# A change to a kernel

A Trainium2 kernel in raw Bass. Each change is traced through the code before it is run; then its result is given, and at the end why.

## The reference

~~~python
import numpy as np
import jax
import jax.numpy as jnp
def _softmax(x, axis=-1):
    return jax.nn.softmax(x, axis=axis)
def _gelu(x):
    return jax.nn.gelu(x, approximate=True)
def _silu(x):
    return jax.nn.silu(x)
def _sigmoid(x):
    return jax.nn.sigmoid(x)
def _layernorm(x, axis=-1, eps=1e-05):
    m = jnp.mean(x, axis=axis, keepdims=True)
    v = jnp.var(x, axis=axis, keepdims=True)
    return (x - m) / jnp.sqrt(v + eps)
def _scatter_add(tgt, idx, src, axis=0):
    return tgt.at[idx].add(src)
def _segment_sum(src, seg, n):
    return jax.ops.segment_sum(src, seg, n)
kernel_name = 'mk_pixart_resid_d1_seqx_r4_b0005e'
def setup_inputs(seed: int=0):
    np.random.seed(seed)
    _w = jnp.asarray
    def _rec_inputs():
        import jax
        import jax.numpy as jnp
        _rk = jax.random.key(seed)
        x = -0.0002928 + 1 * jax.random.normal(jax.random.fold_in(_rk, 1), (16, 128, 512), jnp.float32)
        _lenS = 128 - jax.random.randint(jax.random.fold_in(_rk, 7), (16,), 0, max(1, 128 // 4) + 1, jnp.int32)
        _lenS2 = 128 - jax.random.randint(jax.random.fold_in(_rk, 8), (16,), 0, max(1, 128 // 4) + 1, jnp.int32)
        _ctx_2048P = jax.random.normal(jax.random.fold_in(_rk, 11), (16, 16, 512), jnp.float32)
        _ctx_2048c = jax.random.dirichlet(jax.random.fold_in(_rk, 511), 0.3 * jnp.ones((16,), jnp.float32), (16, 128))
        _ctx_2048t = jnp.einsum('bsk,bkd->bsd', _ctx_2048c, _ctx_2048P)
        _ctx_2048t = _ctx_2048t * jax.lax.rsqrt(jnp.mean(jnp.square(_ctx_2048t)) + 1e-12) * 0.953939
        ctx_2048 = -1.39393e-06 + 0.999914 * (_ctx_2048t + 0.3 * jax.random.normal(jax.random.fold_in(_rk, 611), (16, 128, 512), jnp.float32))
        itok_B_779_1933 = jax.random.randint(jax.random.fold_in(_rk, 12), (16,), 779, 1934, jnp.int32)
        return (x, ctx_2048, itok_B_779_1933)
    x, ctx_2048, itok_B_779_1933 = _rec_inputs()
    def _L0_xcond_setup():
        import jax, jax.numpy as jnp
        import numpy as np
        NUM_HEADS = 8
        HEAD_DIM = 64
        AVG_K_LENGTH = 20
        SCALE = 1.0 / (HEAD_DIM ** 0.5 * float(np.log(AVG_K_LENGTH)))
        key = jax.random.key(seed)
        k1, k2, k3, k4 = jax.random.split(key, 4)
        B, HD, LQ, LK = (4, NUM_HEADS * HEAD_DIM, 512, 512)
        q = jax.random.normal(k1, (B, HD, LQ), dtype=jnp.float32)
        k = jax.random.normal(k2, (B, HD, LK), dtype=jnp.float32)
        v = jax.random.normal(k3, (B, HD, LK), dtype=jnp.float32)
        k_length = jax.random.randint(k4, (B,), 128, LK + 1, dtype=jnp.int32)
        return {'q': q, 'k': k, 'v': v, 'k_length': k_length}
    _L0_xcond_all = _L0_xcond_setup()
    _L0_xcond_in = {k: v for k, v in _L0_xcond_all.items() if k in ()}
    del _L0_xcond_all
    def _L0_ffn_setup():
        import jax, jax.numpy as jnp
        import numpy as np
        NUM_ACT = 2
        key = jax.random.key(seed)
        k1, k2, k3, k4, k5 = jax.random.split(key, 5)
        B, S, D, I, E = (4, 128, 512, 1024, 8)
        x = jax.random.normal(k1, (B, S, D), dtype=jnp.float32)
        gate_w = jax.random.normal(k2, (E, D), dtype=jnp.float32) * 0.02
        w1 = jax.random.normal(k3, (E, I, D), dtype=jnp.float32) * 0.02
        w2 = jax.random.normal(k4, (E, D, I), dtype=jnp.float32) * 0.02
        w3 = jax.random.normal(k5, (E, I, D), dtype=jnp.float32) * 0.02
        return {'x': x, 'gate_w': gate_w, 'w1': w1, 'w2': w2, 'w3': w3}
    _L0_ffn_all = _L0_ffn_setup()
    _L0_ffn_in = {k: v for k, v in _L0_ffn_all.items() if k in ('gate_w', 'w1', 'w2', 'w3')}
    del _L0_ffn_all
    return {'x': x, 'ctx_2048': ctx_2048, 'itok_B_779_1933': itok_B_779_1933, 'L0_ffn_gate_w': _L0_ffn_in['gate_w'], 'L0_ffn_w1': _L0_ffn_in['w1'], 'L0_ffn_w2': _L0_ffn_in['w2'], 'L0_ffn_w3': _L0_ffn_in['w3']}
def reference(x, ctx_2048, itok_B_779_1933, L0_ffn_gate_w, L0_ffn_w1, L0_ffn_w2, L0_ffn_w3):
    import jax
    import jax.numpy as jnp
    def _L0_xcond_ref(q, k, v, k_length):
        import jax, jax.numpy as jnp
        import numpy as np
        NUM_HEADS = 8
        HEAD_DIM = 64
        AVG_K_LENGTH = 20
        SCALE = 1.0 / (HEAD_DIM ** 0.5 * float(np.log(AVG_K_LENGTH)))
        b, hd, lq = q.shape
        lk = k.shape[-1]
        d = hd // NUM_HEADS
        qh = q.reshape(b, NUM_HEADS, d, lq)
        kh = k.reshape(b, NUM_HEADS, d, lk)
        vh = v.reshape(b, NUM_HEADS, d, lk)
        s = SCALE * jnp.log(k_length.astype(jnp.float32))[:, None, None, None]
        attn = jnp.einsum('bhdq,bhdk->bhqk', qh, kh)
        attn = jax.nn.softmax(s * attn, axis=-1)
        out = jnp.einsum('bhqk,bhdk->bhdq', attn, vh)
        return out.reshape(b, hd, lq)
    def _L0_ffn_ref(x, gate_w, w1, w2, w3):
        import jax, jax.numpy as jnp
        import numpy as np
        NUM_ACT = 2
        B, S, D = x.shape
        xt = x.reshape(-1, D)
        scores = jnp.einsum('ti,ei->te', xt, gate_w)
        probs = jax.nn.softmax(scores, axis=-1)
        expert_weights, expert_indices = jax.lax.top_k(probs, NUM_ACT)
        expert_weights = expert_weights / expert_weights.sum(axis=-1, keepdims=True)
        x1 = jax.nn.silu(jnp.einsum('ti,eoi->teo', xt, w1))
        x3 = jnp.einsum('ti,eoi->teo', xt, w3)
        expert_outs_all = jnp.einsum('teo,eio->tei', x1 * x3, w2)
        sel = jnp.take_along_axis(expert_outs_all, expert_indices[:, :, None], axis=1)
        out = jnp.einsum('tai,ta->ti', sel, expert_weights)
        return out.reshape(B, S, D)
    x = x + _L0_xcond_ref(_layernorm(x, axis=-1), ctx_2048, ctx_2048, itok_B_779_1933)
    x = x + _L0_ffn_ref(_layernorm(x, axis=-1), L0_ffn_gate_w, L0_ffn_w1, L0_ffn_w2, L0_ffn_w3)
    return x
_drawn_inputs = setup_inputs
def setup_inputs(seed=0):
    import zlib
    import numpy as np
    out = dict(_drawn_inputs(seed))
    spreads = {}
    factors = {}
    for name, (base, spread) in spreads.items():
        noise = np.random.default_rng([zlib.crc32(name.encode()), seed]).standard_normal(out[name].shape)
        drawn = base * np.exp(spread * noise) if base else spread * noise
        out[name] = jnp.asarray(drawn.astype(out[name].dtype))
    for name, factor in factors.items():
        out[name] = (out[name] * factor).astype(out[name].dtype)
    return out
~~~

## The kernel

This version passes the check below. Parts that the changes do not touch are left out, as marked.

~~~python
from contextlib import ExitStack
import numpy as np
import concourse.bass as bass
from concourse import mybir
ALU = mybir.AluOpType
ACT = mybir.ActivationFunctionType
F32 = mybir.dt.float32
BF16 = mybir.dt.bfloat16
I32 = mybir.dt.int32
U32 = mybir.dt.uint32
AX_X = mybir.AxisListType.X
P = 128
LOOP_FIRST, LOOP_LAST = 2, 6
LEAD = 4
ENGINE_STEPS = {"prep": 10, "keys": 4, "z": 4, "route_a": 6, "route_b": 5}
class Batch:
    def __init__(self, pair, parity, low, high):
        self.pair, self.parity = pair, parity
        self.low, self.high = low, high
    @property
    def n(self):
        return self.pair * 2 + self.parity
    def plus(self, k):
        p = self.parity + k
        return Batch(self.pair + p // 2, p % 2, self.low + k, self.high + k)
    def within(self, first, last):
        inside = first <= self.low and self.high <= last
        assert inside or self.high < first or self.low > last
        return inside
class Steps:
    def __init__(self, wait, sem, index, each):
        self.wait, self.sem, self.index, self.each, self.done = wait, sem, index, each, 0
    def step(self, instruction):
        self.done += 1
        instruction.then_inc(self.sem, 1)
        self.wait(self.sem, self.index * self.each + self.done)
    def end(self):
        assert self.done == self.each, (self.done, self.each)
def build(nc, x, ctx_kv, lengths, wpack, gate_t, out):
    B, HD, L = x.shape
    LK = ctx_kv.shape[2]
    H = 8
    DH = HD // H
    E, _, WLEN = wpack.shape
    D = L
    I = WLEN // (3 * D // P)
    KD, KI = D // P, I // P
    assert WLEN == KD * I * 2 + KI * D and HD == P and L == LK == 512
    SCALE = 1.0 / (64 ** 0.5 * float(np.log(20)))
    EPS = 1e-5
    TOK = B * P
    REG = TOK + P
    T = (2 * TOK + E * (P - 1)) // P
    SURE = 2 * TOK // P
    CH = 1024
    NCH = WLEN // CH
    CH2 = 2 * CH
    NCH2 = WLEN // CH2
    KROWS, MROW = 6 * DH, 6 * DH
    pd = nc.dram_tensor("parts_dram", [B, 2, P, 6, L], BF16, kind="Internal").ap()
    zs = nc.dram_tensor("slots_dram", [E * REG, D], F32, kind="Internal").ap()
    ys = nc.dram_tensor("expert_out_dram", [T * P, D], F32, kind="Internal").ap()
    sums_dram = nc.dram_tensor("sums_dram", [B, H, L], F32, kind="Internal").ap()
    recips_dram = nc.dram_tensor("recips_dram", [B, H, L], F32, kind="Internal").ap()
    maxima_dram = nc.dram_tensor("maxima_dram", [B, 2, H * L], BF16, kind="Internal").ap()
    with ExitStack() as cx:
        def sb(name, shape, dt):
            return cx.enter_context(nc.sbuf_tensor(name, shape, dt))
        def pb(name, shape, dt=F32):
            return cx.enter_context(nc.psum_tensor(name, shape, dt))
        def sem(name):
            return cx.enter_context(nc.semaphore(name))
        xres = sb("xres", [P, B, L], F32)
        W = sb("W", [P, 2 * 2 * WLEN], BF16)
# ... lines 75 to 84 left out
        U = sb("U", [P, 11264], F32)
# ... lines 86 to 90 left out
        cv = sb("cv", [P, LK], F32)
# ... lines 92 to 125 left out
        idx = sb("idx", [P, 2, 2], I32)
        tio_i = sb("tio_i", [P, T + 1], I32)
        tio = sb("tio", [P, 2, T + 1], F32)
        tile_at = sb("tile_at", [P, B], F32)
        upto = sb("upto", [P, E, E], F32)
        tab = sb("tab", [P, 4, T + 1], I32)
        etab = sb("etab", [P, 2, E], I32)
        fidx = sb("fidx", [P, B, 2], I32)
        gexp = sb("gexp", [P, B], F32)
        gate = sb("gate", [P, 2, B], F32)
        small = U[:, 8192:9216]
        t3 = U[:, 7168:7168 + T * (E - 1)].rearrange("p (t e) -> p t e", e=E - 1)
        c3 = U[:, 7680:7680 + 2 * B * E].rearrange("p (n e) -> p n e", e=E)
        k3 = U[:, 7936:7936 + E * B].rearrange("p (e k) -> p e k", k=B)
        tiles, cum, tbase, base, delta, zero_rows = (small[:, n * E:(n + 1) * E] for n in range(6))
        expt, row_t = small[:, 128:128 + T], small[:, 192:192 + T]
        at_base = small[:, 256:256 + 2 * B]
        hb = U[:, 0:1024].bitcast(BF16).rearrange("p (n s i) -> p n s i", n=2, s=2)
        xrow = stage[:, 0, :].rearrange("p (b d) -> p b d", b=2)
        xb = stage[:, 1, 0:512].bitcast(BF16).rearrange("p (s d) -> p s d", s=2)
        xT = U[:, 1024:2048].bitcast(BF16).rearrange("p (b s k t) -> p b s k t", b=2, s=2, k=KD)
        act_g = U[:, 2048:3072]
        hbuf = U[:, 3072:4096]
        hT = U[:, 4096:6144].bitcast(BF16).rearrange("p (b n s k t) -> p b n s k t", b=2, n=2, s=2, k=KI // 2)
# ... lines 150 to 157 left out
        names = """setup numbered consts rows_set gate_in len_in ln_ready sb_ready table_chain
            prep_steps keys_steps first_keys z_steps route_a_steps route_b_steps queries_out keys_out
            sums_out rec_out m_out den_in rec_in m_in cv_in p1_ready p1_used scores_ready exp_done pv_done
            og_ready vt_ps vt_ready u_ready us_ready r_ready t_ready x1_ready x1_kept zt_ps zt_ready
            gate_ready gate_used mask_ready rank_ready rank_used idx_ready rec_ready st1_steps
            st2_steps st1_ready st2_ready prep_done z_ready mt_ready m_steps m_ready chunk_steps
            chunk2_steps w_ready tab_ready zero_out tiles_done x_hi x_lo up_ready silu_done h_ready
            h_hi h_lo yb_ready pool_held dve_held sp_held gexp_ready comb_steps comb_done out_done
            attn_done routed cnt_ready zero_ready tables_done cv_zero table_prep""".split()
        S = {n: sem(n) for n in names}
        loads = [sem(f"loads{i}") for i in range(2)]
        st_in = [[sem(f"stack{i}{j}") for j in range(2)] for i in range(2)]
        slots_out = [sem(f"slots_out{i}") for i in range(2)]
        w_in = [sem(f"w_in{i}") for i in range(2)]
        w2_in = [sem(f"w2_in{i}") for i in range(2)]
        xrow_in = [sem(f"xrow_in{i}") for i in range(2)]
        xt_in = [sem(f"xt_in{i}") for i in range(2)]
        ht_in = [sem(f"ht_in{i}") for i in range(2)]
        y_out = [sem(f"y_out{i}") for i in range(2)]
        g_in = [sem(f"g_in{i}") for i in range(4)]
        def slots(engine, body):
            for b in range(-3, 2 * LOOP_FIRST):
                body(Batch(b // 2, b % 2, b, b))
            with engine.Fori(LOOP_FIRST, LOOP_LAST) as i:
                for par in range(2):
                    body(Batch(i, par, 2 * LOOP_FIRST + par, 2 * LOOP_LAST - 2 + par))
            for b in range(2 * LOOP_LAST, B + 2):
                body(Batch(b // 2, b % 2, b, b))
        N_CONST = 10
        block = cx.enter_context(nc.Block())
        @block.sync
        def _(sp):
            sp.dma_start(len_i[:, :], lengths.partition_broadcast(P)).then_inc(S["len_in"], 16)
            sp.dma_start(gw[:, :, :], gate_t.rearrange("(k p) e -> p k e", p=P)).then_inc(S["gate_in"], 16)
            def reload(b, half_h):
                heads = slice(4 * half_h, 4 * half_h + 4)
                for n, stacked in enumerate((qs, ks)):
                    sp.dma_start(stacked[0:KROWS, b.parity, heads, :],
                                 pd[bass.ds(b.n, 1), n, 4 * DH * half_h:4 * DH * (half_h + 1)].rearrange(
                                     "o (h d) c q -> (o d c) h q", h=4)).then_inc(st_in[b.parity][half_h], 16)
            def store_parts(b, n):
                dst = pd[bass.ds(b.n, 1), n].rearrange("o p c q -> (o p) c q")
                src = parts[:, b.parity]
                for first, count, part in ((0, 3, 0), (3, 2, 1), (5, 1, 2)):
                    values = src[:, 0:count, :] if n == 0 else \
                        src[:, 3 + part:4 + part, :].to_broadcast([P, count, L])
                    sp.dma_start(dst[:, first:first + count, :], values).then_inc(S[("queries_out", "keys_out")[n]], 16)
            def slot(b):
# ... lines 206 to 231 left out
                if ahead2:
                    sp.wait_ge(S["prep_done"], b.n + 3)
                    sp.nop().then_inc(S["sp_held"], 1)
                    store_parts(pbt, 0)
                    sp.wait_ge(S["keys_out"], b.n * 48 + 144)
                    sp.nop().then_inc(S["sp_held"], 1)
                    sp.wait_ge(S["queries_out"], b.n * 48 + 144)
                    sp.nop().then_inc(S["sp_held"], 1)
                    if b.within(0, B - 1):
                        sp.wait_ge(S["scores_ready"], b.n * 32 + 16)
# ... lines 242 to 246 left out
                if behind:
                    sp.wait_ge(S["rec_out"], b.n * 16)
                    sp.nop().then_inc(S["sp_held"], 1)
                    if b.within(2, B):
                        sp.wait_ge(S["r_ready"], b.n - 1)
# ... lines 252 to 261 left out
                if pbt.within(0, B - 1):
                    if nb.within(0, B - 1):
                        sp.wait_ge(S["vt_ps"], b.n + 2)
                    sp.dma_start(cv[:, :], ctx_kv[bass.ds(pbt.n, 1)].rearrange("o p q -> p (o q)")) \
                        .then_inc(S["cv_in"], 16)
            slots(sp, slot)
            sp.wait_ge(S["cv_zero"], 1)
            sp.wait_ge(S["zero_ready"], 1)
            for e in range(0, E, 2):
                r = sp.value_load(etab[0:1, 0, e:e + 1], min_val=0, max_val=E * REG - P)
                sp.dma_start(zs[bass.ds(r, P), :], cv[:, :]).then_inc(S["zero_out"], 16)
            sp.wait_ge(S["zero_out"], 16 * E)
            for i in range(2):
                sp.wait_ge(slots_out[i], 32 * (B // 2))
            sp.wait_ge(S["tab_ready"], 1)
            def load_row(t, par):
                r = sp.value_load(tab[0:1, 0, bass.ds(t, 1)], min_val=0, max_val=E * REG - P)
                sp.dma_start(xrow[:, par, :], zs[bass.ds(r, P), :]).then_inc(xrow_in[par], 16)
            def turn_x(t, par, first=False):
                sp.wait_ge(S["x_lo"], t + 1)
                if not first:
                    sp.wait_ge(S["up_ready"], t * 2 - 2)
                sp.nop().then_inc(S["sp_held"], 1)
                sp.dma_start_transpose(xT[:, par].rearrange("p s k t -> p (s k) t"),
                                       xb[:, :, :].rearrange("p s d -> p (s d)")).then_inc(xt_in[par], 16)
            def turn_h(t, par, first=False):
                for n in range(2):
                    sp.wait_ge(S["h_lo"], t * 2 + n + 1)
                    if not first and n == 0:
                        sp.nop().then_inc(S["sp_held"], 1)
                        sp.wait_ge(S["tiles_done"], t)
                    sp.nop().then_inc(S["sp_held"], 1)
                    sp.dma_start_transpose(hT[:, par, n].rearrange("p s k t -> p (s k) t"),
                                           hb[:, n].rearrange("p s i -> p (s i)")).then_inc(ht_in[n], 16)
            def store_tile(t, par):
                sp.wait_ge(S["yb_ready"], t + 1)
                sp.dma_start(ys[bass.ds(t * P, P), :], yb[:, par, :]).then_inc(y_out[par], 16)
            def step(t, par, first=False, x=True, row=True):
                turn_h(t, par, first)
                if x:
                    turn_x(t + 2, par)
                if row:
                    load_row(t + 4, par)
                if not first:
                    store_tile(t - 1, 1 - par)
            for t in range(2):
                load_row(t, t)
            for t in range(2):
                turn_x(t, t, first=True)
                load_row(t + 2, t)
            step(0, 0, first=True)
            with sp.Fori(0, (T - 5) // 2) as i:
                step(i * 2 + 1, 1)
# ... lines 315 to 320 left out
            with sp.Fori(0, B) as b:
                sp.wait_ge(S["comb_done"], b + 1)
                sp.dma_start(out[bass.ds(b, 1)].rearrange("o p d -> p o d"), xres[:, bass.ds(b, 1), :]) \
                    .then_inc(S["out_done"], 16)
            sp.wait_ge(S["out_done"], 16 * B)
        @block.gpsimd
        def _(pool):
            g = nc.gpsimd
            def hold(semaphore, value):
                pool.wait_ge(semaphore, value)
                g.nop().then_inc(S["pool_held"], 1)
            c = S["consts"]
            g.memset(mhalf[:, :], -0.5).then_inc(c, 1)
            g.memset(zero[:, :], 0.0).then_inc(c, 1)
            hold(c, 2)
            def constants():
# ... lines 337 to 358 left out
                hold(c, N_CONST)
            def high_low(steps, dst_hi, dst_lo, src, tmp=None, moving=False):
                if moving:
                    steps.step(g.tensor_tensor(dst_hi, src, zero[:, :].to_broadcast(src.shape), ALU.add))
                else:
                    steps.step(g.tensor_scalar(dst_hi, src, 1.0, 0.0, ALU.mult, ALU.add))
                steps.step(g.tensor_tensor(tmp if tmp is not None else dst_lo, src, dst_hi, ALU.subtract))
            def split_chunk(n, n_pair, par):
                steps = Steps(hold, S["chunk_steps"], n, 2)
                hold(w_in[par], n_pair * 16 + 16)
                col = n * CH
                high_low(steps, W[:, bass.ds(col, CH)], W[:, bass.ds(col + WLEN, CH)], stage[:, par, :], moving=True)
                steps.end()
            def slot(b):
# ... lines 373 to 395 left out
                if b.within(1, 1):
                    for n in range(2):
                        pool.dma_start(stage[:, n, :], wpack[0, :, n * CH:(n + 1) * CH]).then_inc(w_in[n], 16)
                if b.within(2, 1 + NCH):
                    n = b.n - 2
# ... lines 401 to 404 left out
                    if b.within(1 + NCH, 1 + NCH):
                        g.nop().then_inc(S["w_ready"], 1)
                pv2 = b.plus(-2)
                if pv2.within(0, B - 1):
                    hold(S["idx_ready"], b.n - 1)
                    for a in range(2):
                        pool.indirect_dma_start(
                            out=zs[:, :], out_offset=bass.IndirectOffsetOnAxis(ap=idx[:, b.parity, a:a + 1], axis=0),
                            in_=z[:, b.parity, :], in_offset=None).then_inc(slots_out[b.parity], 16)
                lb = b.plus(3)
                if lb.within(1, 1):
# ... lines 416 to 419 left out
                    if lb.within(2, B - 1):
                        hold(S["keys_out"], b.n * 48 + 96)
                    pt = parts[:, lb.parity]
                    high_low(st, pt[:, 3, :], None, cin[:, lb.parity, :], rest[:, :])
                    high_low(st, pt[:, 4, :], pt[:, 5, :], rest[:, :])
                    st.end()
                pv = b.plus(-1)
                if pv.within(0, B - 1):
                    hold(S["t_ready"], b.n)
                    if pv.within(1, B - 1):
                        hold(S["x1_kept"], b.n - 1)
                    xr = xres[:, bass.ds(pv.n, 1), :].rearrange("p o q -> p (o q)")
                    g.tensor_tensor(x1[:, :], xr, tb[:, :], ALU.add).then_inc(S["x1_ready"], 1)
                    hold(S["st2_ready"], b.n)
                    st = Steps(hold, S["z_steps"], pv.n, ENGINE_STEPS["z"])
                    if pv.within(2, B - 1):
                        hold(S["zt_ps"], b.n - 2)
                        hold(slots_out[pv.parity], pv.pair * 32)
                    st.step(g.tensor_scalar(zsc[:, 0:1], mv2[:, 1:2], EPS, 1.0, ALU.add, ALU.mult))
                    st.step(g.tensor_tensor(zsc[:, 1:2], zsc[:, 0:1], mhalf[:, :], ALU.pow))
                    st.step(g.tensor_scalar(zsc[:, 2:3], mv2[:, 0:1], -1.0, 0.0, ALU.mult, ALU.add))
                    st.step(g.tensor_scalar(z[:, pv.parity, :], x1[:, :], zsc[:, 2:3], zsc[:, 1:2], ALU.add, ALU.mult))
# ... lines 442 to 444 left out
            def expert(e, e_par):
                def load(ch):
                    pool.dma_start(stage2[:, ch % 2, :], wpack[bass.ds(e, 1), :, ch * CH2:(ch + 1) * CH2].rearrange(
                        "o p c -> p (o c)")).then_inc(w2_in[ch % 2], 16)
                for ch in range(2):
                    load(ch)
                for ch in range(NCH2):
                    steps = Steps(hold, S["chunk2_steps"], (e - 1) * NCH2 + ch, 2)
                    hold(w2_in[ch % 2], (e - 1) * (8 * NCH2) + (16 * (ch // 2) + 16))
                    col = e_par * half + ch * CH2
                    high_low(steps, W[:, col:col + CH2], W[:, col + WLEN:col + WLEN + CH2], stage2[:, ch % 2, :])
                    steps.end()
                    if ch + 2 < NCH2:
                        load(ch + 2)
                g.nop().then_inc(S["w_ready"], 1)
            hold(S["attn_done"], 1)
            hold(S["tables_done"], 1)
            hold(xrow_in[0], 16)
            expert(1, 1)
            with pool.Fori(1, E // 2) as i:
                for par in range(2):
                    e = i * 2 + par
                    last = pool.value_load(etab[0:1, 1, bass.ds(e - 2, 1)], min_val=1, max_val=T + 1)
                    hold(S["tiles_done"], last)
                    expert(e, par)
            hold(y_out[0], 16 * ((T + 1) // 2))
            hold(y_out[1], 16 * (T // 2))
            def gather(b, r):
                for a in range(2):
                    pool.indirect_dma_start(
                        out=gb[:, r, a, :], out_offset=None, in_=ys[:, :],
                        in_offset=bass.IndirectOffsetOnAxis(ap=fidx[:, b, a:a + 1], axis=0)) \
                        .then_inc(g_in[r], 16)
# ... lines 478 to 482 left out
        def _(act):
            s = nc.scalar
            act.wait_ge(S["len_in"], 16)
            s.activation(len_f[:, :], len_i[:, :], ACT.Copy).then_inc(S["ln_ready"], 1)
            act.wait_ge(S["ln_ready"], 1)
            s.activation(sb_col[:, :], len_f[:, :], ACT.Ln).then_inc(S["ln_ready"], 1)
            def slot(b):
                nb, pv, pv2 = b.plus(1), b.plus(-1), b.plus(-2)
                full, behind = b.within(0, B - 1), pv.within(0, B - 1)
                if b.within(-2, -2):
                    act.wait_ge(S["rows_set"], 3)
                    s.activation(ks[MROW:MROW + 2], ks[MROW:MROW + 2], ACT.Copy, bias=1.0).then_inc(S["rows_set"], 1)
                def exps(w, us_):
                    if not full:
                        return
                    for u in us_:
                        j, kk = u // 2, u % 2
                        if u == 0 and (w >= 2 or b.within(1, B - 1)):
                            act.wait_ge(S["pv_done"], b.n * 4 + (w - 1))
                        act.wait_ge(S["scores_ready"], b.n * 32 + (8 * w + u + 1))
                        s.activation(probs[:, w % 2, j, kk, :], sc[u % 2][:, :], ACT.Exp) \
                            .then_inc(S["exp_done"], 1)
                def take_out(bb, gr):
                    act.wait_ge(S["pv_done"], bb.n * 4 + 2 * gr + 2)
                    if bb.within(1, B - 1):
                        act.wait_ge(S["u_ready"], bb.n)
                        act.wait_ge(S["sums_out"], bb.n * 32)
                    s.activation(og[:, gr, :], ob[:, :], ACT.Copy).then_inc(S["og_ready"], 1)
                exps(0, range(0, 3))
                if pv2.within(0, B - 1):
                    act.wait_ge(S["zt_ps"], b.n - 1)
                    if b.within(3, B + 1):
                        act.wait_ge(S["gate_ready"], b.n - 2)
                    s.activation(zt[:, :, :].rearrange("p k t -> p (k t)"), misc[:, :], ACT.Copy) \
                        .then_inc(S["zt_ready"], 1)
# ... lines 518 to 521 left out
                if nb.within(0, B - 1):
                    act.wait_ge(S["vt_ps"], b.n + 2)
                    s.activation(vt[:, nb.parity, :, :, 0:DH], misc[:, :].rearrange("p (k h d) -> p k h d", k=4, h=H),
                                 ACT.Copy).then_inc(S["vt_ready"], 1)
                exps(1, range(0, 4))
                if pv.within(0, B - 1):
                    act.wait_ge(S["u_ready"], b.n)
                    if pv.within(1, B - 1):
                        act.wait_ge(S["t_ready"], b.n - 1)
                    s.activation(us[:, :], misc[:, :], ACT.Copy).then_inc(S["us_ready"], 1)
                exps(1, range(4, 8))
# ... lines 533 to 537 left out
                if behind:
                    act.wait_ge(S["x1_ready"], b.n)
                    s.activation(xres[:, bass.ds(pv.n, 1), :].rearrange("p o q -> p (o q)"), x1[:, :], ACT.Copy) \
                        .then_inc(S["x1_kept"], 1)
                exps(3, range(5, 8))
            slots(act, slot)
            act.wait_ge(S["routed"], 1)
            s.activation(gexp[:, :], gexp[:, :], ACT.Exp).then_inc(S["gexp_ready"], 1)
            act.wait_ge(S["cv_zero"], 1)
            act.wait_ge(S["zero_ready"], 1)
            for e in range(1, E, 2):
                r = act.value_load(etab[0:1, 0, e:e + 1], min_val=0, max_val=E * REG - P)
                act.dma_start(zs[bass.ds(r, P), :], cv[:, :]).then_inc(S["zero_out"], 16)
            s.activation(len_f[:, 0:1], zero[:, :], ACT.Silu).then_inc(S["table_prep"], 1)
            def x_high(t, par, first=False):
                act.wait_ge(xrow_in[par], (t - par) * 8 + 16)
                if not first:
                    act.wait_ge(xt_in[1 - par], (t - 1 - (1 - par)) * 8 + 16)
                s.activation(xb[:, 0, :], xrow[:, par, :], ACT.Copy).then_inc(S["x_hi"], 1)
            def tile(t, par, first=False, x=True):
                if not first:
                    act.wait_ge(S["h_ready"], t * 2)
                for n in range(2):
                    act.wait_ge(S["up_ready"], t * 2 + n + 1)
                    s.activation(act_g[:, n * 512:(n + 1) * 512], up[n][0], ACT.Silu).then_inc(S["silu_done"], 1)
                if x:
                    x_high(t + 2, par)
# ... lines 565 to 573 left out
        def _(dve):
            v = nc.vector
            dve.wait_ge(S["ln_ready"], 2)
            v.tensor_scalar(sb_col[:, :], sb_col[:, :], SCALE, None, ALU.mult).then_inc(S["sb_ready"], 1)
            def number():
                dve.wait_ge(S["consts"], N_CONST)
# ... lines 580 to 590 left out
            def set_rows():
                v.memset(mask_sum[:, :], 0.0).then_inc(S["rows_set"], 1)
                v.memset(ks[96:128], 0.0).then_inc(S["rows_set"], 1)
                v.memset(qs[96:128], 0.0).then_inc(S["rows_set"], 1)
                dve.wait_ge(S["rows_set"], 3)
            def slot(b):
                nb, pv, pv2, ahead2 = b.plus(1), b.plus(-1), b.plus(-2), b.plus(2)
                def maxima(ks_):
                    for i in ks_:
                        k = (i + LEAD) % 16
                        bb = nb if i + LEAD < 16 else ahead2
                        if not bb.within(0, B - 1):
                            continue
                        if k == 0 and bb.within(2, B - 1):
                            dve.wait_ge(S["mt_ready"], bb.n - 1)
                        dve.wait_ge(S["p1_ready"], bb.n * 16 + (k + 1))
                        v.tensor_reduce(nm[:, bb.parity, 2 * k:2 * k + 2],
                                        p1[k % 2][:, :].rearrange("p (c k) -> p c k", c=2), AX_X, ALU.max,
                                        negate=True).then_inc(S["p1_used"], 1)
                routes = pv2.within(0, B - 1)
                maxima(range(0, 2))
                if routes:
                    a_steps = Steps(dve.wait_ge, S["route_a_steps"], pv2.n, ENGINE_STEPS["route_a"])
                    dve.wait_ge(S["gate_ready"], b.n - 1)
                    two = experts2[:, bass.ds(pv2.n, 1), :].rearrange("p o a -> p (o a)")
                    v.nop().then_inc(S["dve_held"], 1)
                    a_steps.step(v.max(sorted8[:, :], misc[:, 0:E]))
                    v.nop().then_inc(S["dve_held"], 1)
# ... lines 619 to 659 left out
                if routes:
                    row = rows[:, bass.ds(pv2.n, 1), :].rearrange("p o a -> p (o a)")
                    b_steps.step(v.tensor_reduce(row, place[:, 0:2, :], AX_X, ALU.add))
                    if b.within(4, B + 1):
                        dve.wait_ge(slots_out[pv2.parity], pv2.pair * 32)
                    v.nop().then_inc(S["dve_held"], 1)
                    b_steps.step(v.tensor_copy(idx[:, b.parity, :], row))
                    b_steps.end()
# ... lines 668 to 690 left out
                if pv.within(0, B - 1):
# ... lines 692 to 695 left out
                    if ahead2.within(0, B - 1):
                        dve.wait_ge(S["prep_done"], b.n + 3)
                    v.tensor_tensor(tb[:, :], misc[:, :], us[:, :], ALU.mult).then_inc(S["t_ready"], 1)
                maxima(range(13, 15))
                if b.within(-2, -2):
                    number()
                if pv.within(0, B - 1):
# ... lines 703 to 707 left out
                    dve.wait_ge(S["st2_steps"], b.n)
                    if pv.within(1, B - 1):
                        dve.wait_ge(S["z_ready"], b.n - 1)
                    v.nop().then_inc(S["dve_held"], 1)
                    v.bn_aggr(mv2[:, :], st2[:, :]).then_inc(S["st2_ready"], 1)
                maxima(range(15, 16))
                if b.within(B, B):
                    v.memset(cv[:, :], 0.0).then_inc(S["cv_zero"], 1)
            slots(dve, slot)
            st = Steps(dve.wait_ge, S["table_chain"], 1, 7)
            link = st.step
            dve.wait_ge(S["pv_done"], 4 * B)
            link(v.tensor_tensor(gexp[:, :].unsqueeze(2), scores2[:, :, 1:2], scores2[:, :, 0:1], ALU.subtract))
            v.nop().then_inc(S["routed"], 1)
            chosen = experts2[:, :, :].rearrange("p b a -> p (b a)").unsqueeze(2)
            link(v.tensor_tensor(c3, numbers[:, :].unsqueeze(1).to_broadcast([P, 2 * B, E]),
                                 chosen.to_broadcast([P, 2 * B, E]), ALU.is_equal))
            dve.wait_ge(S["cnt_ready"], 1)
            cnt = misc[:, 0:E]
            link(v.tensor_tensor(zero_rows, cnt, first_rows[:, :], ALU.add))
            link(v.tensor_copy(etab[:, 0, :], zero_rows))
            v.nop().then_inc(S["zero_ready"], 1)
            link(v.tensor_tensor(k3, cnt.unsqueeze(2).to_broadcast([P, E, B]),
                                 tile_at[:, :].unsqueeze(1).to_broadcast([P, E, B]), ALU.is_gt))
            link(v.tensor_reduce(tiles, k3, AX_X, ALU.add))
            link(v.tensor_tensor(upto[:, :, :], upto[:, :, :], tiles.unsqueeze(1).to_broadcast([P, E, E]), ALU.mult))
            link(v.tensor_reduce(cum, upto[:, :, :], AX_X, ALU.add))
            link(v.tensor_scalar(etab[:, 1, :], cum, 1.0, None, ALU.add))
# ... lines 736 to 746 left out
            link(v.tensor_scalar(tab[:, 3, :], tio[:, 0, :], cum[:, E - 1:E], None, ALU.is_le))
            v.nop().then_inc(S["tab_ready"], 1)
            link(v.tensor_tensor(tbase, cum, tiles, ALU.subtract))
            link(v.scalar_tensor_tensor(base, tbase, -float(P), first_rows[:, :], ALU.mult, ALU.add))
            link(v.tensor_tensor(c3, c3, base.unsqueeze(1).to_broadcast([P, 2 * B, E]), ALU.mult))
            link(v.tensor_reduce(at_base, c3, AX_X, ALU.add))
            link(v.tensor_tensor(fidx[:, :, :], rows[:, :, :],
                                 at_base.rearrange("p (b a) -> p b a", a=2), ALU.subtract))
            v.nop().then_inc(S["tables_done"], 1)
            dve.wait_ge(S["gexp_ready"], 1)
            link(v.tensor_scalar(gate[:, 1, :], gexp[:, :], 1.0, None, ALU.add))
            link(v.reciprocal(gate[:, 0, :], gate[:, 1, :]))
            link(v.tensor_tensor(gate[:, 1, :], gexp[:, :], gate[:, 0, :], ALU.mult))
            def take_y(t, par, early=False):
                dve.wait_ge(S["tiles_done"], t + 2)
                if not early:
                    dve.wait_ge(y_out[par], (t - par) * 8)
                v.tensor_copy(yb[:, par, :], ob[:, :]).then_inc(S["yb_ready"], 1)
            def x_low(t, par):
                dve.wait_ge(S["x_hi"], t + 1)
                v.tensor_tensor(xb[:, 1, :], xrow[:, par, :], xb[:, 0, :], ALU.subtract).then_inc(S["x_lo"], 1)
            def tile(t, par, first=False, early=False, x=True):
                for n in range(2):
                    half_h = hbuf[:, n * 512:(n + 1) * 512]
                    dve.wait_ge(S["silu_done"], t * 2 + n + 1)
                    if not first:
                        dve.wait_ge(S["h_lo"], t * 2 + n - 1)
                    v.tensor_tensor(half_h, up[n][1], act_g[:, n * 512:(n + 1) * 512], ALU.mult) \
                        .then_inc(S["h_ready"], 1)
                    dve.wait_ge(S["h_ready"], t * 2 + n + 1)
                    if not first:
                        dve.wait_ge(ht_in[n], t * 16)
                    v.tensor_copy(hb[:, n, 0, :], half_h).then_inc(S["h_hi"], 1)
                    dve.wait_ge(S["h_hi"], t * 2 + n + 1)
                    v.tensor_tensor(hb[:, n, 1, :], half_h, hb[:, n, 0, :], ALU.subtract).then_inc(S["h_lo"], 1)
                if x:
                    x_low(t + 2, par)
# ... lines 784 to 795 left out
            take_y(T - 1, 0)
            v.nop().then_inc(S["comb_steps"], 1)
            with dve.Fori(0, B // 4) as i:
                for r in range(4):
# ... lines 800 to 802 left out
                    v.scalar_tensor_tensor(xr, gb[:, r, 0, :], gate[:, 0, bass.ds(b, 1)], xr, ALU.mult, ALU.add) \
                        .then_inc(S["comb_steps"], 1)
                    dve.wait_ge(S["comb_steps"], b + 2)
                    v.scalar_tensor_tensor(xr, gb[:, r, 1, :], gate[:, 1, bass.ds(b, 1)], xr, ALU.mult, ALU.add) \
                        .then_inc(S["comb_done"], 1)
        @block.tensor
        def _(pe):
# ... lines 810 to 831 left out
                def score(w, u):
                    j, kk = u // 2, u % 2
                    h, kc = 4 * (w // 2) + j, 2 * (w % 2) + kk
                    if w == 0 and u == 0:
                        if b.within(0, 0):
                            pe.wait_ge(S["rows_set"], 4)
                        pe.wait_ge(S["m_in"], b.n * 16 + 16)
                    if w or u >= 2 or b.within(1, B - 1):
                        pe.wait_ge(S["exp_done"], b.n * 32 + (8 * w + u - 1))
                    m.matmul(sc[u % 2][:, :], ks[:, b.parity, h, kc * P:(kc + 1) * P], qs[:, b.parity, h, :],
                             start=True, stop=True).then_inc(S["scores_ready"], 1)
# ... lines 843 to 920 left out
            slots(pe, slot)
            pe.wait_ge(S["og_ready"], 2 * B)
            m.nop().then_inc(S["attn_done"], 1)
            pe.wait_ge(S["rank_used"], B)
            pe.wait_ge(S["route_b_steps"], ENGINE_STEPS["route_b"] * B)
            m.matmul(misc[:, 0:E], onesb[:, :], mask_sum[:, :], start=True, stop=True).then_inc(S["cnt_ready"], 1)
            pe.wait_ge(S["tab_ready"], 1)
            m.nop().then_inc(S["tiles_done"], 1)
            def split_products(bank, part_of, w_off, n_chunks, stride, col):
                for k in range(n_chunks):
                    for n, (s_part, w_part) in enumerate(((0, 0), (0, 1), (1, 0))):
                        at_w = w_off + (w_part * WLEN + col + k * stride)
                        ins = m.matmul(bank, part_of(s_part, k), W[:, bass.ds(at_w, 512)],
                                       start=(k == 0 and n == 0), stop=(k == n_chunks - 1 and n == 2))
                return ins
            def half_of(t):
                e = pe.value_load(tab[0:1, 1, bass.ds(t, 1)], min_val=0, max_val=1)
                return e * half
            def up_tile(t, par, first=False):
                ready = pe.value_load(tab[0:1, 2, bass.ds(t, 1)], min_val=1, max_val=E)
                off = half_of(t)
                pe.wait_ge(S["w_ready"], ready)
                pe.wait_ge(xt_in[par], (t - par) * 8 + 16)
                for n in range(2):
                    if not first:
                        pe.wait_ge(S["h_ready"], t * 2 - 1 + n)
                    for wn in range(2):
                        ins = split_products(up[n][wn], lambda s_part, k: xT[:, par, s_part, k, :], off, KD, I,
                                             wn * KD * I + n * 512)
                    ins.then_inc(S["up_ready"], 1)
            def down_tile(t, par, first=False):
                off = half_of(t)
                for n in range(2):
                    pe.wait_ge(ht_in[n], t * 16 + 16)
                if not first:
                    pe.wait_ge(S["yb_ready"], t)
                ins = split_products(ob[:, :], lambda s_part, k: hT[:, par, k // 4, s_part, k % 4, :], off, KI, D,
                                     2 * KD * I)
                ins.then_inc(S["tiles_done"], 1)
            def maybe_tile(t, par):
                before_needed = pe.value_load(tab[0:1, 3, bass.ds(t, 1)], min_val=0, max_val=1)
# ... lines 962 to 965 left out
                with pe.Else():
                    pe.wait_ge(xt_in[par], (t - par) * 8 + 16)
                    pe.wait_ge(S["h_ready"], t * 2)
                    for n in range(2):
                        m.nop().then_inc(S["up_ready"], 1)
                    with pe.If(before_needed > 0):
                        down_tile(t - 1, 1 - par)
                    with pe.Else():
                        for n in range(2):
                            pe.wait_ge(ht_in[n], t * 16)
                        pe.wait_ge(S["yb_ready"], t - 1)
                        m.nop().then_inc(S["tiles_done"], 1)
                    pe.wait_ge(S["h_ready"], t * 2 + 2)
            up_tile(0, 0, first=True)
            up_tile(1, 1)
            down_tile(0, 0, first=True)
            up_tile(2, 0)
            down_tile(1, 1)
            with pe.Fori(1, SURE // 2) as i:
                up_tile(i * 2 + 1, 1)
                down_tile(i * 2, 0)
# ... lines 987 to 994 left out
            with pe.Else():
                for n in range(2):
                    pe.wait_ge(ht_in[n], T * 16)
                pe.wait_ge(S["yb_ready"], T - 1)
                m.nop().then_inc(S["tiles_done"], 1)
def kernel(x, ctx_2048, itok_B_779_1933, L0_ffn_gate_w, L0_ffn_w1, L0_ffn_w2, L0_ffn_w3):
    import concourse.bacc as _bacc
    from concourse.bass_utils import run_bass_kernel_spmd as _run
    def chunked(w):
        w = np.asarray(w)
        e, o, i = w.shape
        return w.transpose(0, 2, 1).reshape(e, i // P, P, o).transpose(0, 2, 1, 3).reshape(e, P, i // P * o)
# ... lines 1007 to 1015 left out
    args = [nc.dram_tensor(n, a.shape, mybir.dt.from_np(a.dtype), kind="ExternalInput").ap() for n, a in arrays.items()]
    out = nc.dram_tensor("out_dram", arrays["x_dram"].shape, F32, kind="ExternalOutput").ap()
# ... lines 1018 to 1021 left out
~~~

## The check

Each version is built for the chip and then run in the instruction-level simulator with its race detector on. The run must end, and the outputs must be finite and agree with the reference within bounds. A version can fail by a data race, a semaphore race, a deadlock, NaN or inf, wrong values, a read of memory that it has not written, or a refusal by the build. The simulator fills memory that was never written with NaN and refuses most reads of bytes that still belong to an earlier tile.

## Change 1, to the kernel above

~~~diff
--- before.py
+++ after.py
@@ -129,7 +129,7 @@
         tile_at = sb("tile_at", [P, B], F32)
         upto = sb("upto", [P, E, E], F32)
         tab = sb("tab", [P, 4, T + 1], I32)
-        etab = sb("etab", [P, 2, E], I32)
+        etab = sb("etab", [P, 3, E], I32)
         fidx = sb("fidx", [P, B, 2], I32)
         gexp = sb("gexp", [P, B], F32)
         gate = sb("gate", [P, 2, B], F32)
@@ -140,6 +140,7 @@
         tiles, cum, tbase, base, delta, zero_rows = (small[:, n * E:(n + 1) * E] for n in range(6))
         expt, row_t = small[:, 128:128 + T], small[:, 192:192 + T]
         at_base = small[:, 256:256 + 2 * B]
+        count_t, counts2 = small[:, 320:320 + T], small[:, 384:386]
         hb = U[:, 0:1024].bitcast(BF16).rearrange("p (n s i) -> p n s i", n=2, s=2)
         xrow = stage[:, 0, :].rearrange("p (b d) -> p b d", b=2)
         xb = stage[:, 1, 0:512].bitcast(BF16).rearrange("p (s d) -> p s d", s=2)
@@ -162,7 +163,7 @@
             gate_ready gate_used mask_ready rank_ready rank_used idx_ready rec_ready st1_steps
             st2_steps st1_ready st2_ready prep_done z_ready mt_ready m_steps m_ready chunk_steps
             chunk2_steps w_ready tab_ready zero_out tiles_done x_hi x_lo up_ready silu_done h_ready
-            h_hi h_lo yb_ready pool_held dve_held sp_held gexp_ready comb_steps comb_done out_done
+            h_hi h_lo yb_ready pool_held dve_held sp_held gexp_ready comb_steps comb_done out_done rows_zero
             attn_done routed cnt_ready zero_ready tables_done cv_zero table_prep""".split()
         S = {n: sem(n) for n in names}
         loads = [sem(f"loads{i}") for i in range(2)]
@@ -265,15 +266,8 @@
                     sp.dma_start(cv[:, :], ctx_kv[bass.ds(pbt.n, 1)].rearrange("o p q -> p (o q)")) \
                         .then_inc(S["cv_in"], 16)
             slots(sp, slot)
-            sp.wait_ge(S["cv_zero"], 1)
-            sp.wait_ge(S["zero_ready"], 1)
-            for e in range(0, E, 2):
-                r = sp.value_load(etab[0:1, 0, e:e + 1], min_val=0, max_val=E * REG - P)
-                sp.dma_start(zs[bass.ds(r, P), :], cv[:, :]).then_inc(S["zero_out"], 16)
-            sp.wait_ge(S["zero_out"], 16 * E)
             for i in range(2):
                 sp.wait_ge(slots_out[i], 32 * (B // 2))
-            sp.wait_ge(S["tab_ready"], 1)
             def load_row(t, par):
                 r = sp.value_load(tab[0:1, 0, bass.ds(t, 1)], min_val=0, max_val=E * REG - P)
                 sp.dma_start(xrow[:, par, :], zs[bass.ds(r, P), :]).then_inc(xrow_in[par], 16)
@@ -304,8 +298,10 @@
                     load_row(t + 4, par)
                 if not first:
                     store_tile(t - 1, 1 - par)
-            for t in range(2):
-                load_row(t, t)
+            sp.dma_start(xrow[:, 0, :], zs[0:P, :]).then_inc(xrow_in[0], 16)
+            sp.wait_ge(S["zero_out"], 16 * (1 + T - SURE + E))
+            sp.wait_ge(S["tab_ready"], 1)
+            load_row(1, 1)
             for t in range(2):
                 turn_x(t, t, first=True)
                 load_row(t + 2, t)
@@ -423,6 +419,12 @@
                     high_low(st, pt[:, 3, :], None, cin[:, lb.parity, :], rest[:, :])
                     high_low(st, pt[:, 4, :], pt[:, 5, :], rest[:, :])
                     st.end()
+                if b.within(0, 0):
+                    g.memset(z[:, 0, :], 0.0).then_inc(S["rows_zero"], 1)
+                    hold(S["rows_zero"], 1)
+                    pool.dma_start(zs[0:P, :], z[:, 0, :]).then_inc(S["zero_out"], 16)
+                    for t in range(SURE, T):
+                        pool.dma_start(ys[t * P:(t + 1) * P, :], z[:, 0, :]).then_inc(S["zero_out"], 16)
                 pv = b.plus(-1)
                 if pv.within(0, B - 1):
                     hold(S["t_ready"], b.n)
@@ -432,6 +434,8 @@
                     g.tensor_tensor(x1[:, :], xr, tb[:, :], ALU.add).then_inc(S["x1_ready"], 1)
                     hold(S["st2_ready"], b.n)
                     st = Steps(hold, S["z_steps"], pv.n, ENGINE_STEPS["z"])
+                    if pv.within(0, 0):
+                        hold(S["zero_out"], 16 * (1 + T - SURE))
                     if pv.within(2, B - 1):
                         hold(S["zt_ps"], b.n - 2)
                         hold(slots_out[pv.parity], pv.pair * 32)
@@ -457,9 +461,15 @@
                     if ch + 2 < NCH2:
                         load(ch + 2)
                 g.nop().then_inc(S["w_ready"], 1)
+            hold(S["cv_zero"], 1)
+            hold(S["zero_ready"], 1)
+            for e in range(E):
+                r = pool.value_load(etab[0:1, 0, e:e + 1], min_val=0, max_val=E * REG - P)
+                pool.dma_start(zs[bass.ds(r, P), :], cv[:, :]).then_inc(S["zero_out"], 16)
             hold(S["attn_done"], 1)
             hold(S["tables_done"], 1)
-            hold(xrow_in[0], 16)
+            for par in range(2):
+                hold(xt_in[par], 16)
             expert(1, 1)
             with pool.Fori(1, E // 2) as i:
                 for par in range(2):
@@ -467,8 +477,9 @@
                     last = pool.value_load(etab[0:1, 1, bass.ds(e - 2, 1)], min_val=1, max_val=T + 1)
                     hold(S["tiles_done"], last)
                     expert(e, par)
-            hold(y_out[0], 16 * ((T + 1) // 2))
-            hold(y_out[1], 16 * (T // 2))
+            for par in range(2):
+                stored = pool.value_load(etab[0:1, 2, par:par + 1], min_val=16, max_val=16 * ((T + 1) // 2))
+                hold(y_out[par], stored)
             def gather(b, r):
                 for a in range(2):
                     pool.indirect_dma_start(
@@ -543,11 +554,6 @@
             slots(act, slot)
             act.wait_ge(S["routed"], 1)
             s.activation(gexp[:, :], gexp[:, :], ACT.Exp).then_inc(S["gexp_ready"], 1)
-            act.wait_ge(S["cv_zero"], 1)
-            act.wait_ge(S["zero_ready"], 1)
-            for e in range(1, E, 2):
-                r = act.value_load(etab[0:1, 0, e:e + 1], min_val=0, max_val=E * REG - P)
-                act.dma_start(zs[bass.ds(r, P), :], cv[:, :]).then_inc(S["zero_out"], 16)
             s.activation(len_f[:, 0:1], zero[:, :], ACT.Silu).then_inc(S["table_prep"], 1)
             def x_high(t, par, first=False):
                 act.wait_ge(xrow_in[par], (t - par) * 8 + 16)
@@ -725,7 +731,8 @@
             dve.wait_ge(S["cnt_ready"], 1)
             cnt = misc[:, 0:E]
             link(v.tensor_tensor(zero_rows, cnt, first_rows[:, :], ALU.add))
-            link(v.tensor_copy(etab[:, 0, :], zero_rows))
+            link(v.tensor_copy(etab[:, 0, 1:E], zero_rows[:, 1:E]))
+            link(v.tensor_scalar(etab[:, 0, 0:1], zero_rows[:, 0:1], float(P), None, ALU.max))
             v.nop().then_inc(S["zero_ready"], 1)
             link(v.tensor_tensor(k3, cnt.unsqueeze(2).to_broadcast([P, E, B]),
                                  tile_at[:, :].unsqueeze(1).to_broadcast([P, E, B]), ALU.is_gt))
@@ -752,6 +759,10 @@
             link(v.tensor_reduce(at_base, c3, AX_X, ALU.add))
             link(v.tensor_tensor(fidx[:, :, :], rows[:, :, :],
                                  at_base.rearrange("p (b a) -> p b a", a=2), ALU.subtract))
+            link(v.tensor_scalar(count_t, tio[:, 0, 1:T + 1], cum[:, E - 1:E], None, ALU.is_le))
+            for par in range(2):
+                link(v.tensor_reduce(counts2[:, par:par + 1], count_t[:, par:T:2], AX_X, ALU.add))
+            link(v.tensor_scalar(etab[:, 2, 0:2], counts2, 16.0, None, ALU.mult))
             v.nop().then_inc(S["tables_done"], 1)
             dve.wait_ge(S["gexp_ready"], 1)
             link(v.tensor_scalar(gate[:, 1, :], gexp[:, :], 1.0, None, ALU.add))
@@ -924,8 +935,6 @@
             pe.wait_ge(S["rank_used"], B)
             pe.wait_ge(S["route_b_steps"], ENGINE_STEPS["route_b"] * B)
             m.matmul(misc[:, 0:E], onesb[:, :], mask_sum[:, :], start=True, stop=True).then_inc(S["cnt_ready"], 1)
-            pe.wait_ge(S["tab_ready"], 1)
-            m.nop().then_inc(S["tiles_done"], 1)
             def split_products(bank, part_of, w_off, n_chunks, stride, col):
                 for k in range(n_chunks):
                     for n, (s_part, w_part) in enumerate(((0, 0), (0, 1), (1, 0))):
@@ -937,9 +946,13 @@
                 e = pe.value_load(tab[0:1, 1, bass.ds(t, 1)], min_val=0, max_val=1)
                 return e * half
             def up_tile(t, par, first=False):
-                ready = pe.value_load(tab[0:1, 2, bass.ds(t, 1)], min_val=1, max_val=E)
-                off = half_of(t)
-                pe.wait_ge(S["w_ready"], ready)
+                if first:
+                    off = 0
+                    pe.wait_ge(S["w_ready"], 1)
+                else:
+                    ready = pe.value_load(tab[0:1, 2, bass.ds(t, 1)], min_val=1, max_val=E)
+                    off = half_of(t)
+                    pe.wait_ge(S["w_ready"], ready)
                 pe.wait_ge(xt_in[par], (t - par) * 8 + 16)
                 for n in range(2):
                     if not first:
@@ -977,6 +990,8 @@
                         m.nop().then_inc(S["tiles_done"], 1)
                     pe.wait_ge(S["h_ready"], t * 2 + 2)
             up_tile(0, 0, first=True)
+            pe.wait_ge(S["tab_ready"], 1)
+            m.nop().then_inc(S["tiles_done"], 1)
             up_tile(1, 1)
             down_tile(0, 0, first=True)
             up_tile(2, 0)
~~~

### Trace

1. The hunks in order.
 - `etab` becomes `[P, 3, E]`. The views `count_t` = `small[:, 320:359]` and `counts2` = `small[:, 384:386]` are new, as is semaphore `rows_zero`.
 - SP loses its waits on `cv_zero` and `zero_ready` and its even zero-fills. `xrow[:, 0, :]` now loads from static `zs[0:P]`. The `zero_out` wait and the `tab_ready` wait move behind that load.
 - Pool in slot 0 clears `z[:, 0, :]` and copies it to `zs[0:P]` and to `ys` tiles SURE..T-1. In slot 1 it holds on `zero_out`.
 - Pool takes over all eight tail zero-fills. Expert 1 waits on `xt_in` instead of `xrow_in[0]`. The wait before the gathers becomes a loaded value.
 - ACT loses its two waits and its odd zero-fills.
 - DVE splits the write of `etab[:, 0]` and computes per-parity store counts.
 - PE moves the `tab_ready` wait and the `tiles_done` nop behind `up_tile(0)`, which uses offset 0 and `w_ready` 1.

2. Constants: B=16, TOK=2048, REG=2176, E=8, T=(4096+1016)//128=39, SURE=32, WLEN=12288, NCH=12. `zero_out` receives 1+7=8 increments in slot 0, making 128, and 8 in the tail, making 256. The slot 1 hold is `16 * (1 + T - SURE)` = 128. SP waits for `16 * (1 + T - SURE + E)` = 256. The tail fills are issued on Pool after the hold for 128, so neither threshold can be met by the wrong increments. As the Trainium skill's DMA page warns, only a full count means all data has landed; both waits are for the full count.

3. Is `z[:, 0, :]` overwritten while the fills still read it? The memset increments `rows_zero`, and `hold(S["rows_zero"], 1)` precedes the DMAs. The first real write of `z[:, 0]` is the fourth z step at `pv` 0, in slot 1, after the hold on 128. Loop slots have low 4 or 5, so `within(0, 0)` never fires there. That closes it.

4. Can the zero of `zs[0:P]` land over scattered rows? The first scatter is at `pv2` 0, slot 2, on the same engine after the 128 hold. The first fill is therefore complete before any scatter is issued.

5. SP's early read of `zs[0:P]`: it follows `slots_out[i] >= 256` for both parities, so all scatters have landed. Does a tail fill overlap this read? `etab[:, 0, 0:1]` is `max(zero_rows, 128)`, so expert 0's fill starts at row 128 or later; with expert regions starting REG apart the others lie from 2176 on. If expert 0 had fewer than 128 rows, the first fill supplies the zeros. The highest start for expert 0 is 2048, ending at 2176, inside its region. The definition of `first_rows` is left out.

6. Is `stage` free when `xrow` is loaded? `xrow` and `xb` alias `stage[:, 0]` and `stage[:, 1]`. Weight chunks 0..11 are split in slots 2..13, each ending in a hold. The last scatters are issued in slots 16 and 17, so `slots_out` at 256 orders SP after those splits. ACT writes `xb` after `xrow_in[0]`, so it inherits the order.

7. PE starts `up_tile(0)` without `tab_ready`. Could its `up` banks or `xT` collide with table work? It waits `xt_in[0] >= 16`; that transpose waits `x_lo >= 1`. The printed definition of `x_low` comes after the whole table chain on DVE, which itself waited `cnt_ready`; the call lines are left out, but DVE is one in-order stream and they follow the definition. So the count in `misc` was read before `up` is written. `w_ready >= 1` comes from slot 13. Offset 0 is right as long as expert 0 has at least one token; about 512 of 4096 choices are expected. `up_tile(1)` reads `tab` only after the moved `tab_ready` wait.

8. The moved nop gives `tiles_done` 1. Does firing before `up_tile(0)` completes hurt? Pool's wait for expert 2 is `cum[0] + 1`, at least 2 with expert 0 populated. `turn_h(1)` waits for 1 but writes `hT[:, 1]`, first used then. `take_y(0)` waits for 2. No reader depends on the matmuls through that nop.

9. Deadlock check on `hold(xt_in[par], 16)`. `xt_in[1]` needs `x_hi` 2 and `x_lo` 2, then `xrow_in[1]`, then `zero_out` 256 and `tab_ready`. Pool issues the eight fills before this hold, after `cv_zero` (slot 16 on DVE) and `zero_ready`; neither needs expert 1. `gexp_ready` on ACT no longer stands behind any fill. `attn_done` precedes `cnt_ready` on PE. The printed edges form no cycle; the call order of `x_high` and `x_low` is left out. The old guarantee of `xrow_in[0]`, namely scatters and fills complete, is still implied by `xt_in[1]`.

10. New DVE work: `tab[:, 3, t]` is `tio[0, t] <= total`, used for tile t-1, so `tio[:, 0, 1:T+1] <= total` marks tile t. `count_t[:, 0:39:2]` has 20 columns and `1:39:2` has 19. For 36 tiles the values are 18 and 18, times 16 = 288 each, within 16..320. Each `link` waits; `tables_done` follows, and Pool holds on it before reading `etab[:, 2]`. Extra links only extend `table_chain` beyond 7; the printed code calls no `end()` on this chain. Columns 320..386 do not meet `at_base` (256..288) or `row_t` (192..231). `etab` grows 32 bytes per partition.

11. The shortened wait before the gathers. Can a partial count from two stores of one parity satisfy it? `take_y(t)` waits `y_out[par] >= (t - par) * 8`, the full sum of earlier stores of that parity, so only one is in flight; 288 means tiles 0..34 of parity 0 have landed.

12. Does a gather then collide with later padding stores? `fidx` names rows of real tiles only, while late stores write rows of tiles at or beyond the total. If a gather counts as reading all of `ys`, those late stores would be unordered with it. The kernel before the change already has scatters into `zs[:, :]` unordered with tail fills at disjoint rows: `zero_ready` does not wait for the last scatters, and that version passes. This points to indexed rows being what is compared. Never-written rows are covered too: tiles 32..38 of `ys` were cleared, and tiles 0..31 always exist. SP's 256 wait orders the clear before its stores.

13. The destination `gb` is defined in left-out lines. If it shared bytes with tile buffers, early gathers could clash with padding tiles; no printed line shows that. The remaining gather lines are left out as well.

14. Weighing: no printed step reaches a certain fault. The riskiest new access is the gather beside late padding stores, closed by `stored` covering every real tile and by disjoint rows; the early `zs[0:P]` load is closed by `slots_out` and the `max` with 128. The forecast is a pass, with a race at the gathers as the main remaining doubt.

Verdict before the run: it passes the check (chance of passing: 69 in 100).

### Result

The version passed the check. It also gave the right result on a Trainium2 chip.

## Why change 1 passed

A near version produced NaN or inf:

~~~text
NonfiniteError: slots_dram has 64512 nan elements, 98.4375%
~~~

From that version to this one (the hunks that bear on the fault; 2 others are left out):

~~~diff
--- before.py
+++ after.py
@@ -300,4 +300,5 @@
                     store_tile(t - 1, 1 - par)
             sp.dma_start(xrow[:, 0, :], zs[0:P, :]).then_inc(xrow_in[0], 16)
+            sp.wait_ge(S["zero_out"], 16 * (1 + T - SURE + E))
             sp.wait_ge(S["tab_ready"], 1)
             load_row(1, 1)
@@ -419,4 +420,10 @@
                     high_low(st, pt[:, 4, :], pt[:, 5, :], rest[:, :])
                     st.end()
+                if b.within(0, 0):
+                    g.memset(z[:, 0, :], 0.0).then_inc(S["rows_zero"], 1)
+                    hold(S["rows_zero"], 1)
+                    pool.dma_start(zs[0:P, :], z[:, 0, :]).then_inc(S["zero_out"], 16)
+                    for t in range(SURE, T):
+                        pool.dma_start(ys[t * P:(t + 1) * P, :], z[:, 0, :]).then_inc(S["zero_out"], 16)
                 pv = b.plus(-1)
                 if pv.within(0, B - 1):
@@ -453,4 +462,9 @@
                         load(ch + 2)
                 g.nop().then_inc(S["w_ready"], 1)
+            hold(S["cv_zero"], 1)
+            hold(S["zero_ready"], 1)
+            for e in range(E):
+                r = pool.value_load(etab[0:1, 0, e:e + 1], min_val=0, max_val=E * REG - P)
+                pool.dma_start(zs[bass.ds(r, P), :], cv[:, :]).then_inc(S["zero_out"], 16)
             hold(S["attn_done"], 1)
             hold(S["tables_done"], 1)
@@ -704,4 +718,6 @@
                     v.bn_aggr(mv2[:, :], st2[:, :]).then_inc(S["st2_ready"], 1)
                 maxima(range(15, 16))
+                if b.within(B, B):
+                    v.memset(cv[:, :], 0.0).then_inc(S["cv_zero"], 1)
             slots(dve, slot)
             st = Steps(dve.wait_ge, S["table_chain"], 1, 7)
@@ -716,4 +732,7 @@
             cnt = misc[:, 0:E]
             link(v.tensor_tensor(zero_rows, cnt, first_rows[:, :], ALU.add))
+            link(v.tensor_copy(etab[:, 0, 1:E], zero_rows[:, 1:E]))
+            link(v.tensor_scalar(etab[:, 0, 0:1], zero_rows[:, 0:1], float(P), None, ALU.max))
+            v.nop().then_inc(S["zero_ready"], 1)
             link(v.tensor_tensor(k3, cnt.unsqueeze(2).to_broadcast([P, E, B]),
                                  tile_at[:, :].unsqueeze(1).to_broadcast([P, E, B]), ALU.is_gt))
~~~

The place most likely to break is the padding of each expert's rows. `load_row` always reads 128 rows of `zs`, but the scatters write only routed rows. The change moves all the clearing to Pool: `pool.dma_start(zs[bass.ds(r, P), :], cv[:, :])` for every expert, from the row `etab[:, 0]` names. For expert 0 that row is raised to at least `P`, and rows 0..127 are cleared in slot 0, before any scatter. `sp.wait_ge(S["zero_out"], 16 * (1 + T - SURE + E))` is 16 × 16 = 256, every fill, so no indexed load starts sooner. The static `zs[0:P]` load may precede the tail fills, since they start at row 128 or later.

The near version lacks these fills, the `cv` clear, the start rows and the wait. Its message counts 64512 NaN elements at 98.4375%, so 65536 in all: 128 rows of 512, of which 126 were never written. That is likely a load of an expert's last tile holding two routed rows; the message does not name the load.

The deciding rule is that memory never written holds NaN. It comes from the check's text, and the message shows it. The kernel before the change already had the eight tail fills, on SP and ACT; the slot 0 fills and the raised start row for expert 0 are new.

The trace in hindsight. The forecast was right. Steps 2 and 5 decided it: the 128 and 256 thresholds, and the fill rows against the static load. One clause is wrong: step 9 says that `gexp_ready` "no longer stands behind any fill", but before the change ACT already issued that activation ahead of its waits and fills. Nothing in the forecast rests on it. Step 5 speaks of the zeros only for an expert 0 below 128 rows; it does not say that each expert's last tile needs its fill, which is what the near version's message likely shows. Steps 5, 7, 9, 10 and 13 rest partly on left-out lines (`first_rows`, call order, `tio`, `gb`), and step 12 on a guess about how indexed accesses are compared. The pass settles for the checker the doubts about gathers beside late stores and about `gb`. The separate chip run gave the right result. An expert 0 with no tokens, step 7's condition, is not run.

To carry over. When a change moves the zero-fill of padding rows to another engine and lets one load run before it, check that every fixed-size load has each row written by a scatter or a fill, and that its waits cover all the fills it needs.
